# A change to a kernel

A Trainium2 kernel in Tile for eight cores. Each change is traced through the code before it is run; then its result is given, and at the end why.

## The inputs

From the reference program:

~~~python
kernel_name = 'mk_vit_tower_cls_d1_tok_img4096_r4_869221'
~~~

The reference program's inputs, by name, type and shape, before any split over the cores:

~~~text
x: bfloat16 [32, 128, 64, 2]
cls_tok: bfloat16 [1, 1, 1024]
L0_tok_log_dt: bfloat16 [128]
L0_tok_B: bfloat16 [128, 64, 2]
L0_tok_inv_A_real: bfloat16 [128, 64]
L0_tok_A_imag: bfloat16 [128, 64]
L0_attn_Wq: bfloat16 [1024, 1024]
L0_attn_Wk: bfloat16 [256, 1024]
L0_attn_Wv: bfloat16 [256, 1024]
L0_attn_Wo: bfloat16 [1024, 1024]
L0_ffn_w: bfloat16 [1024, 1024]
L0_ffn_b: bfloat16 [1024]
~~~

## The kernel

This version passes the check below.

~~~python
import math
import ml_dtypes
import numpy as np
import concourse.bass as bass
from concourse import mybir
BF = mybir.dt.bfloat16
F32 = mybir.dt.float32
ALU = mybir.AluOpType
ACTF = mybir.ActivationFunctionType
AX = mybir.AxisListType
ALL = ("core_a", "core_b", "hbm")
G8 = [list(range(8))]
MAGIC = 12582912.0
TWO_PI = 6.2831845
NEG = -1.0e30
LV = [float(i) for i in range(16)] + [16.0 * i for i in range(8)] + [128.0 * i for i in range(8)] + [1.0]
NL = len(LV)
def input_shard_spec():
    return {
        "x": (None, ALL, None, None),
        "L0_tok_log_dt": (ALL,),
        "L0_tok_B": (ALL, None, None),
        "L0_tok_inv_A_real": (ALL, None),
        "L0_tok_A_imag": (ALL, None),
        "L0_attn_Wq": (ALL, None),
        "L0_attn_Wk": (ALL, None),
        "L0_attn_Wv": (ALL, None),
        "L0_attn_Wo": (ALL, None),
        "L0_ffn_w": (ALL, None),
    }
def _rope_tables():
    DH = 32
    inv_freq = (1.0 / np.float32(500000.0) ** (np.arange(0, DH, 2, dtype=np.float32) / np.float32(DH))).astype(np.float32)
    wavelen = 2.0 * math.pi / inv_freq
    cut_lo, cut_hi = 2048 / 4.0, 2048 / 1.0
    inv2 = np.where(wavelen > cut_hi, inv_freq / 32.0, inv_freq)
    smooth = (2048 / wavelen - 1.0) / (4.0 - 1.0)
    smoothed = (1.0 - smooth) * inv2 / 32.0 + smooth * inv2
    med = ~(wavelen < cut_hi) & ~(wavelen > cut_lo)
    inv2 = np.where(med, smoothed, inv2).astype(np.float32)
    pos = np.arange(1, 129, dtype=np.float32)
    fr = pos[None, :] * inv2[:, None]
    emb = np.concatenate([fr, fr], axis=0)
    return np.tile(np.cos(emb), (4, 1)), np.tile(np.sin(emb), (4, 1))
def _constants():
    p = np.arange(128)
    ident = np.eye(128, dtype=np.float32)
    q, k = np.meshgrid(p, p, indexing="ij")
    mask = np.where(k <= q, 0.0, NEG).astype(np.float32)
    cos, sin = _rope_tables()
    R = np.zeros((128, 128), np.float32)
    for a in range(4):
        for d in range(16):
            R[32 * a + d, 32 * a + d + 16] = -1.0
            R[32 * a + d + 16, 32 * a + d] = 1.0
    rot = R.T
    vm = np.zeros((2, 128, 128), np.float32)
    sel = np.zeros((2, 128, 128), np.float32)
    for j in range(2):
        for a in range(4):
            vm[j, 32 * a + j, 32 * a:32 * a + 32] = 1.0
            sel[j, 32 * a + j, :] = 1.0
    mean = np.full((128, 128), 1.0 / 1024.0, np.float32)
    blocks = [mask, cos, sin, rot, vm[0], vm[1], vm[0].T, vm[1].T, sel[0], sel[1], mean]
    cb = np.concatenate(blocks, axis=1).astype(ml_dtypes.bfloat16)
    sgn = np.where(p < 64, 1.0, -1.0).astype(np.float32)
    cf = np.zeros((128, 64), np.float32)
    cf[:, :NL] = np.array(LV, np.float32)[None, :]
    cf[:, 40] = sgn
    cf[:, 41] = math.pi / 2
    cf[:, 42] = -MAGIC
    cf[:, 43] = 1.0
    cf[:, 44] = 1.0e-5
    c1 = np.concatenate([ident.astype(ml_dtypes.bfloat16), cf.view(ml_dtypes.bfloat16)], axis=1)
    return c1, cb
def kernel(tc, ins, outs):
    nc = tc.nc
    out = outs[0]
    idn_np, cb_np = _constants()
    idn_d = nc.inline_tensor(idn_np, name="c_ident")
    cb_d = nc.inline_tensor(cb_np, name="c_bf")
    V, S, T, P, Y = nc.vector, nc.scalar, nc.tensor, nc.gpsimd, nc.sync
    mm = T.matmul
    with tc.sbuf_pool(name="sb", bufs=1) as sb, tc.sbuf_pool(name="wk", bufs=2) as wk, \
            tc.sbuf_pool(name="rawp", bufs=3) as rawp, \
            tc.psum_pool(name="ps", bufs=2) as ps:
        def acc(name, dt=F32, n=512, p=128, tag="m"):
            return ps.tile([p, n], dt, name=name, tag=tag, bufs=4 if tag == "t" else 2)
        S.preload_act_table_set("natural_log_exp_and_others")
        ldt = sb.tile([128, 16], BF, name="ldt")
        S.dma_start(out=ldt[:], in_=ins["L0_tok_log_dt"][:].rearrange("(o h) -> o h", o=1).broadcast_to([128, 16]))
        prm = sb.tile([16, 256], BF, name="prm")
        Y.dma_start(out=prm[:, 0:64], in_=ins["L0_tok_inv_A_real"][:, :])
        c1 = sb.tile([128, 256], BF, name="c1")
        Y.dma_start(out=c1[:], in_=idn_d[:, :])
        cf = c1[:, 128:256].bitcast(F32)
        idn = c1[:, 0:128]
        S.dma_start(out=prm[:, 64:128], in_=ins["L0_tok_A_imag"][:, :])
        S.dma_start(out=prm[:, 128:256], in_=ins["L0_tok_B"][:, :, :].rearrange("h n s -> h (n s)"))
        xs = sb.tile([128, 4, 128], BF, name="xs")
        Y.dma_start(out=xs[:], in_=ins["x"][:, :, :, :].rearrange("(t c) h n s -> (c h) t (n s)", t=4))
        wa = sb.tile([128, 1024], BF, name="wa", tag="wa")
        Y.dma_start(out=wa[:], in_=ins["L0_attn_Wq"][:, :])
        wb = sb.tile([64, 1024], BF, name="wb")
        P.dma_start(out=wb[0:32, :], in_=ins["L0_attn_Wk"][:, :])
        P.dma_start(out=wb[32:64, :], in_=ins["L0_attn_Wv"][:, :])
        wo = sb.tile([128, 1024], BF, name="wo", tag="wo")
        Y.dma_start(out=wo[:], in_=ins["L0_attn_Wo"][:, :])
        wf = sb.tile([128, 1024], BF, name="wf", tag="wf")
        Y.dma_start(out=wf[:], in_=ins["L0_ffn_w"][:, :])
        cb = sb.tile([128, 11 * 128], BF, name="cb")
        Y.dma_start(out=cb[:], in_=cb_d[:, :])
        cls = sb.tile([1, 1024], BF, name="cls")
        Y.dma_start(out=cls[:], in_=ins["cls_tok"][0, :, :])
        bB = sb.tile([128, 1024], BF, name="bB")
        Y.dma_start(out=bB[:], in_=ins["L0_ffn_b"][:].rearrange("(o f) -> o f", o=1).broadcast_to([128, 1024]))
        def cbk(i):
            return cb[:, i * 128:(i + 1) * 128]
        MASK, COS, SIN, ROT, VM, BD, SEL, MEAN = cbk(0), cbk(1), cbk(2), cbk(3), [cbk(4), cbk(5)], [cbk(6), cbk(7)], [cbk(8), cbk(9)], cbk(10)
        SGN, HPI, NMAG, ONE, EPS = (cf[:, 40 + i:41 + i] for i in range(5))
        sw = sb.tile([128, 48, 32], BF, name="sw")
        rw = sb.tile([128, 48, 8, 32], BF, name="rw")
        so = sb.tile([128, 8, 128], BF, name="so")
        ro = sb.tile([128, 8, 8, 128], BF, name="ro")
        sf = sb.tile([128, 8, 128], BF, name="sf")
        rf = sb.tile([128, 8, 8, 128], BF, name="rf")
        sh = sb.tile([128, 8, 512], BF, name="sh", tag="B8")
        rh = sb.tile([128, 8, 512], BF, name="rh")
        og = [nc.dram_tensor(f"ogd{b}", [8, 128, 1024], BF) for b in range(2)]
        ol = [sb.tile([128, 8, 512], BF, name=f"ol{i}") for i in range(2)]
        with tc.collective(replica_groups=G8, shared_outs=[rw[:], ro[:], rf[:], rh[:]] + [o_[:, :, :] for o_ in og] + [o_[:] for o_ in ol], sems=10) as cc:
            sem = cc.sems
            pp = acc("pp", tag="t")
            for i, src in enumerate([prm[:, 0:64], prm[:, 64:128], prm[:, 128:256:2], prm[:, 129:256:2]]):
                for hf in range(2):
                    mm(pp[64 * hf:64 * hf + 64, 16 * i:16 * i + 16], src, idn[0:16, 0:16], start=True, stop=True)
            par = sb.tile([128, 64], F32, name="par")
            V.tensor_copy(par[:], pp[:, 0:64])
            Aim, Br, Bi = par[:, 16:32], par[:, 32:48], par[:, 48:64]
            dt_t = sb.tile([128, 16], F32, name="dt_t")
            S.activation(dt_t[:], ldt[:], ACTF.Exp)
            eA = sb.tile([128, 16], F32, name="eA")
            S.activation(eA[:], par[:, 0:16], ACTF.Exp)
            a_re = sb.tile([128, 16], F32, name="a_re")
            V.scalar_tensor_tensor(a_re[:], eA[:], -1.0, dt_t[:], op0=ALU.mult, op1=ALU.mult)
            fq = sb.tile([128, 16], F32, name="fq")
            V.scalar_tensor_tensor(fq[:], Aim, 1.0 / (2.0 * math.pi), dt_t[:], op0=ALU.mult, op1=ALU.mult)
            Lb = cf[:, 0:NL].unsqueeze(1).broadcast_to([128, 16, NL])
            yt = wk.tile([128, 16, NL], F32, name="yt", tag="scs")
            V.tensor_tensor(yt[:], fq[:].unsqueeze(2).broadcast_to([128, 16, NL]), Lb, op=ALU.mult)
            rt = wk.tile([128, 16, NL], F32, name="rt", tag="ri")
            V.tensor_scalar(rt[:], yt[:], MAGIC, MAGIC, op0=ALU.add, op1=ALU.subtract)
            V.tensor_tensor(yt[:], yt[:], rt[:], op=ALU.subtract)
            ab = wk.tile([128, 16, NL], F32, name="ab", tag="scs")
            V.scalar_tensor_tensor(ab[:], yt[:], -1.0, yt[:], op0=ALU.mult, op1=ALU.max)
            ar = wk.tile([128, 16, NL], F32, name="ar", tag="ri")
            P.tensor_tensor(ar[:], a_re[:].unsqueeze(2).broadcast_to([128, 16, NL]), Lb, op=ALU.mult)
            E = wk.tile([128, 16, NL], F32, name="E", tag="xq")
            S.activation(E[:], ar[:], ACTF.Exp)
            Pt = sb.tile([128, 16, 16], F32, name="Pt")
            Qt = sb.tile([128, 16, 16], F32, name="Qt")
            Rt = sb.tile([128, 16, 17], F32, name="Rt")
            It = sb.tile([128, 16, 17], F32, name="It")
            lo, hi = slice(0, 64), slice(64, 128)
            S.activation(Rt[:], ab[:, :, 16:33], ACTF.Sin, bias=HPI, scale=-TWO_PI)
            S.activation(It[:], yt[:, :, 16:33], ACTF.Sin, scale=TWO_PI)
            S.activation(Pt[lo], ab[lo, :, 0:16], ACTF.Sin, bias=cf[lo, 41:42], scale=-TWO_PI)
            S.activation(Pt[hi], yt[hi, :, 0:16], ACTF.Sin, scale=TWO_PI)
            S.activation(Qt[lo], yt[lo, :, 0:16], ACTF.Sin, scale=-TWO_PI)
            last_sin = S.activation(Qt[hi], ab[hi, :, 0:16], ACTF.Sin, bias=cf[hi, 41:42], scale=-TWO_PI)
            Rm = sb.tile([128, 16, 17], F32, name="Rm")
            Im = sb.tile([128, 16, 17], F32, name="Im")
            V.tensor_tensor(Rm[:], Rt[:], E[:, :, 16:33], op=ALU.mult)
            V.tensor_tensor(Im[:], It[:], E[:, :, 16:33], op=ALU.mult)
            Pm = sb.tile([128, 16, 16], BF, name="Pm")
            Qm = sb.tile([128, 16, 16], BF, name="Qm")
            P.tensor_tensor(Pm[:], Pt[:], E[:, :, 0:16], op=ALU.mult)
            P.tensor_tensor(Qm[:], Qt[:], E[:, :, 0:16], op=ALU.mult)
            def sm(name):
                return sb.tile([128, 16], F32, name=name)
            d1, d2, rec, u1, u2, qr, qi = (sm(f"sm{i}") for i in range(7))
            P.tensor_tensor(d1[:], eA[:], eA[:], op=ALU.mult)
            P.tensor_tensor(d2[:], Aim, Aim, op=ALU.mult)
            P.tensor_tensor(d1[:], d1[:], d2[:], op=ALU.add)
            V.reciprocal(rec[:], d1[:])
            P.tensor_tensor(u1[:], Bi, Aim, op=ALU.mult)
            P.tensor_tensor(u2[:], Br, eA[:], op=ALU.mult)
            P.tensor_tensor(u1[:], u1[:], u2[:], op=ALU.subtract)
            V.scalar_tensor_tensor(qr[:], u1[:], 2.0, rec[:], op0=ALU.mult, op1=ALU.mult)
            u3, u4 = sm("u3"), sm("u4")
            P.tensor_tensor(u3[:], Bi, eA[:], op=ALU.mult)
            P.tensor_tensor(u4[:], Br, Aim, op=ALU.mult)
            P.tensor_tensor(u3[:], u3[:], u4[:], op=ALU.add)
            V.scalar_tensor_tensor(qi[:], u3[:], -2.0, rec[:], op0=ALU.mult, op1=ALU.mult)
            er, ei = Rm[:, :, 16], Im[:, :, 16]
            g1, g2, g3, g4, Gr, Gi = (sm(f"g{i}") for i in range(6))
            V.scalar_tensor_tensor(g1[:], er, -1.0, qr[:], op0=ALU.add, op1=ALU.mult)
            V.tensor_tensor(g2[:], ei, qi[:], op=ALU.mult)
            V.tensor_tensor(Gr[:], g1[:], g2[:], op=ALU.subtract)
            V.scalar_tensor_tensor(g3[:], er, -1.0, qi[:], op0=ALU.add, op1=ALU.mult)
            V.tensor_tensor(g4[:], ei, qr[:], op=ALU.mult)
            V.tensor_tensor(Gi[:], g3[:], g4[:], op=ALU.add)
            def bc8(t):
                return t[:].unsqueeze(2).broadcast_to([128, 16, 8])
            v1, v2, v3, v4, Vr, Vi = (sb.tile([128, 16, 8], F32, name=f"v{i}") for i in range(6))
            V.tensor_tensor(v1[:], Rm[:, :, 8:16], bc8(Gr), op=ALU.mult)
            V.tensor_tensor(v2[:], Im[:, :, 8:16], bc8(Gi), op=ALU.mult)
            V.tensor_tensor(Vr[:], v1[:], v2[:], op=ALU.subtract)
            V.tensor_tensor(v3[:], Im[:, :, 8:16], bc8(Gr), op=ALU.mult)
            V.tensor_tensor(v4[:], Rm[:, :, 8:16], bc8(Gi), op=ALU.mult)
            V.tensor_tensor(Vi[:], v3[:], v4[:], op=ALU.add)
            cps, cqs = acc("cps", tag="t"), acc("cqs", tag="t")
            for t in range(4):
                cs = slice(128 * t, 128 * t + 128)
                for s in range(2):
                    mm(cps[64 * s:64 * s + 64, cs], xs[:, t, s::2], idn, start=True, stop=True)
                    mm(cqs[64 * s:64 * s + 64, cs], xs[:, t, 1 - s::2], idn, start=True, stop=True)
            CT = sb.tile([128, 16, 32], BF, name="CT", tag="CT")
            CQ = sb.tile([128, 16, 32], BF, name="CQ", tag="CQ")
            V.tensor_scalar(CT[:], cps[:].rearrange("p (c h) -> p h c", h=16), SGN, None, op0=ALU.mult)
            V.tensor_scalar(CQ[:], cqs[:].rearrange("p (c h) -> p h c", h=16), -1.0, None, op0=ALU.mult)
            wac = sb.tile([128, 1024], BF, name="wac", tag="w2a")
            wbc = sb.tile([64, 1024], BF, name="wbc", tag="w2b")
            rs = sb.tile([128, 2], F32, name="rs")
            for i, (src, dst, n) in enumerate([(wa, wac, 128), (wb, wbc, 64)]):
                S.activation(dst[:], src[:], ACTF.Identity, accum_out=rs[0:n, i:i + 1])
                P.tensor_scalar(rs[0:n, i:i + 1], rs[0:n, i:i + 1], -1.0 / 1024.0, None, op0=ALU.mult)
                S.activation(dst[:], src[:], ACTF.Identity, bias=rs[0:n, i:i + 1])
            for hf in range(2):
                tp = acc(f"twq{hf}", BF, 1024, tag="t")
                for k in range(4):
                    kk = 4 * hf + k
                    T.transpose(tp[:, k * 192:k * 192 + 128], wac[:, kk * 128:kk * 128 + 128], idn)
                    T.transpose(tp[:, k * 192 + 128:k * 192 + 192], wbc[:, kk * 128:kk * 128 + 128], idn[0:64, 0:64])
                S.copy(sw[:, 24 * hf:24 * hf + 24, :].rearrange("p k f -> p (k f)"), tp[:, 0:768])
            for i in range(4):
                us = slice(12 * i, 12 * i + 12)
                cc.remote_dma_broadcast_einops(rw[:, us], sw[:, us], remote_sem=sem[0], repeat="R p u d -> S p u R d")
            cc.wait_inc(sem[0], 64, acquire=[rw[:]])
            Re = wk.tile([128, 16, 8, 16], BF, name="Re", tag="hs")
            Ie = wk.tile([128, 16, 8, 16], BF, name="Ie", tag="hs")
            V2 = wk.tile([128, 16, 128], BF, name="V2", tag="xc")
            for g in range(4):
                hs = slice(4 * g, 4 * g + 4)
                S.copy(Re[:, hs], Rm[:, hs, 0:8].unsqueeze(3).broadcast_to([128, 4, 8, 16]))
                S.copy(Ie[:, hs], Im[:, hs, 0:8].unsqueeze(3).broadcast_to([128, 4, 8, 16]))
                Vre = wk.tile([128, 4, 8, 32], BF, name="Vre", tag="ctx")
                Vie = wk.tile([128, 4, 8, 32], BF, name="Vie", tag="ri")
                S.copy(Vre[:], Vr[:, hs].unsqueeze(3).broadcast_to([128, 4, 8, 32]))
                P.tensor_copy(Vie[:], Vi[:, hs].unsqueeze(3).broadcast_to([128, 4, 8, 32]))
                pb = Pm[:, hs].unsqueeze(2).broadcast_to([128, 4, 8, 16])
                qb = Qm[:, hs].unsqueeze(2).broadcast_to([128, 4, 8, 16])
                t1 = wk.tile([128, 4, 8, 16], BF, name="t1", tag="raw")
                t2 = wk.tile([128, 4, 8, 16], BF, name="t2", tag="tc")
                V.tensor_tensor(t1[:], pb, Re[:, hs], op=ALU.mult)
                V.tensor_tensor(t2[:], qb, Ie[:, hs], op=ALU.mult)
                V.tensor_tensor(V2[:, hs].rearrange("p h f -> p (h f)"), t1[:].rearrange("p h b a -> p (h b a)"), t2[:].rearrange("p h b a -> p (h b a)"), op=ALU.add)
                X = sb.tile([128, 4, 8, 32], BF, name="X", tag=f"A8_{g}")
                t3 = wk.tile([128, 4, 8, 32], BF, name="t3", tag="ob")
                t4 = wk.tile([128, 4, 8, 32], BF, name="t4", tag="xT")
                V.tensor_tensor(t3[:], CT[:, hs].unsqueeze(2).broadcast_to([128, 4, 8, 32]), Vre[:], op=ALU.mult)
                V.tensor_tensor(t4[:], CQ[:, hs].unsqueeze(2).broadcast_to([128, 4, 8, 32]), Vie[:], op=ALU.mult)
                V.tensor_tensor(X[:].rearrange("p h b a -> p (h b a)"), t3[:].rearrange("p h b a -> p (h b a)"), t4[:].rearrange("p h b a -> p (h b a)"), op=ALU.add)
                for hp in range(2):
                    kp = ps.tile([128, 512], F32, name="kp", tag="s")
                    for i in range(2):
                        h = 4 * g + 2 * hp + i
                        mm(kp[:, 256 * i:256 * i + 256], V2[:, h], X[:, h % 4].rearrange("p l c -> p (l c)"), start=True, stop=True)
                    h0 = 4 * g + 2 * hp
                    dst = sh[:].rearrange("p S (hl b) -> p hl S b", b=4)[:, h0 * 8:h0 * 8 + 16]
                    srcv = kp[:].rearrange("p (hl S b) -> p hl S b", S=8, b=4)
                    if hp == 0:
                        S.copy(dst, srcv)
                    else:
                        V.tensor_copy(dst, srcv)
            cc.remote_dma_broadcast_einops(rh[:], sh[:], remote_sem=sem[1], rearrange="R p S f -> S p R f")
            cc.wait_inc(sem[1], 16, acquire=[rh[:]])
            ld = S.preload_act_table_set("natural_log_exp_and_others")
            tc.add_manual_dep(ld.ins, last_sin.ins.name, mybir.DependencyInfo(mybir.DependencyClass.NoSync, mybir.DependencyReason.DATA), reason="table")
            state = {"ld": ld}
            def act(*a, **k):
                r = S.activation(*a, **k)
                if state["ld"] is not None:
                    tc.add_manual_dep(r.ins, state["ld"].ins.name, mybir.DependencyInfo(mybir.DependencyClass.NoSync, mybir.DependencyReason.DATA), reason="table")
                return r
            for (src, snd, rcv, sm_i, perm) in ((wo, so, ro, 2, True), (wf, sf, rf, 3, False)):
                if not perm:
                    am = sb.tile([128, 3], F32, name="wam")
                    V.tensor_reduce(am[:, 0:1], wf[:], axis=AX.X, op=ALU.max, apply_absolute_value=True)
                    V.tensor_scalar(am[:, 1:2], am[:, 0:1], 1.0 / 127.0, 1e-8, op0=ALU.mult, op1=ALU.max)
                    V.reciprocal(am[:, 2:3], am[:, 1:2])
                    wq1 = wk.tile([128, 1024], F32, name="wq1", tag="xc")
                    V.tensor_scalar(wq1[:], wf[:], am[:, 2:3], 127.0, op0=ALU.mult, op1=ALU.min)
                    V.tensor_scalar(wq1[:], wq1[:], -128.0, MAGIC, op0=ALU.max, op1=ALU.add)
                    wfq = sb.tile([128, 1024], BF, name="wfq", tag="w2b")
                    V.tensor_scalar(wfq[:], wq1[:], -MAGIC, am[:, 1:2], op0=ALU.add, op1=ALU.mult)
                    src = wfq
                else:
                    wop = sb.tile([128, 2, 4, 4, 32], BF, name="wop", tag="w2a")
                    wv = wo[:].rearrange("p (j a g d) -> p j a g d", j=2, a=4, g=4)
                    for j in range(2):
                        P.tensor_copy(wop[:, j], wv[:, j].rearrange("p a g d -> p g a d"))
                    src = wop[:].rearrange("p j g a d -> p (j g a d)")
                tp = acc(f"two{sm_i}", BF, 1024)
                for k in range(8):
                    s_ap = src[:, k * 128:k * 128 + 128]
                    T.transpose(tp[:, k * 128:k * 128 + 128], s_ap, idn)
                S.copy(snd[:].rearrange("p k f -> p (k f)"), tp[:])
                cc.remote_dma_broadcast_einops(rcv[:], snd[:], remote_sem=sem[sm_i], repeat="R p k f -> S p R k f")
                cc.wait_inc(sem[sm_i], 16, acquire=[rcv[:]])
            def row_stats(src_halves, p, nm):
                st = wk.tile([128, 2, 6], F32, name=f"st{nm}", tag="st")
                for i, s_ in enumerate(src_halves):
                    V.bn_stats(st[0:p, i], s_)
                mv = wk.tile([128, 2], F32, name=f"mv{nm}", tag="mv")
                V.bn_aggr(mv[0:p], st[0:p].rearrange("p a b -> p (a b)"))
                rstd = wk.tile([128, 2], F32, name=f"rstd{nm}", tag="rstd")
                act(rstd[0:p, 0:1], mv[0:p, 1:2], ACTF.Ln, bias=cf[0:p, 44:45])
                act(rstd[0:p, 1:2], rstd[0:p, 0:1], ACTF.Exp, scale=-0.5)
                return mv[0:p, 0:1], rstd[0:p, 1:2]
            mu, rsd = row_stats([cls[:, 0:512], cls[:, 512:1024]], 1, "c")
            clsn = sb.tile([1, 1024], BF, name="clsn")
            V.tensor_scalar(clsn[:], cls[:], mu, rsd, op0=ALU.subtract, op1=ALU.mult)
            ctp = acc("ctp")
            for k in range(8):
                mm(ctp[:, k:k + 1], clsn[:, k * 128:k * 128 + 128], idn[0:1, 0:1], start=True, stop=True)
            xc8 = sb.tile([128, 8], BF, name="xc8")
            V.tensor_copy(xc8[:], ctp[:, 0:8])
            kvp = acc("kvp")
            for j in range(2):
                for k in range(8):
                    mm(kvp[:, j:j + 1], rw[:, 6 * k + 4, 4 * j:4 * j + 4, :].rearrange("p a d -> p (a d)"), xc8[:, k:k + 1], start=(k == 0), stop=(k == 7))
            for j in range(2):
                for k in range(8):
                    mm(kvp[:, 2 + j:3 + j], rw[:, 6 * k + 5, 4 * j:4 * j + 4, :].rearrange("p a d -> p (a d)"), xc8[:, k:k + 1], start=(k == 0), stop=(k == 7))
            kvc = sb.tile([128, 4], F32, name="kvc")
            V.tensor_copy(kvc[:], kvp[:, 0:4])
            vcT = sb.tile([128, 2], BF, name="vcT")
            V.tensor_copy(vcT[:], kvp[:, 2:4])
            vrow = acc("vrow")
            for k in range(8):
                mm(vrow[:, 0:256], xc8[:, k:k + 1].broadcast_to([128, 128]), rw[:, 6 * k + 5].rearrange("p a d -> p (a d)"), start=(k == 0), stop=(k == 7))
            KL, VL = [], []
            for j in range(2):
                kl = sb.tile([128, 128], BF, name=f"KL{j}")
                V.tensor_scalar(kl[:], BD[j], kvc[:, j:j + 1], None, op0=ALU.mult)
                vl = sb.tile([128, 128], BF, name=f"VL{j}")
                V.tensor_tensor(vl[:], vrow[:, j * 128:j * 128 + 128], VM[j], op=ALU.mult)
                KL.append(kl)
                VL.append(vl)
            class Ffn:
                def __init__(self, p, nm):
                    self.p, self.nm = p, nm
                def wo(self, lhs_o, res, i):
                    p, nm = self.p, self.nm
                    if i == 0:
                        self.hp = []
                    hp_ = acc(f"h1{nm}{i}")
                    self.hp.append(hp_)
                    for n_, l in enumerate(lhs_o):
                        mm(hp_[0:p], l, ro[:, 4 * i:4 * i + 4, n_, :], start=(n_ == 0), stop=False)
                    res(hp_, i)
                def quant(self, bias_rows):
                    p, nm, hp_ = self.p, self.nm, self.hp
                    mu, rsd = row_stats([hp_[0][0:p], hp_[1][0:p]], p, nm)
                    h1 = self.h1 = wk.tile([128, 1024], F32, name=f"hs{nm}", tag="hs")
                    xc = wk.tile([128, 1024], F32, name=f"xc{nm}", tag="xc")
                    for i in range(2):
                        hsl = slice(512 * i, 512 * i + 512)
                        V.tensor_scalar(xc[0:p, hsl], hp_[i][0:p], mu, None, op0=ALU.subtract)
                    sc = self.sc = wk.tile([128, 4], F32, name=f"sc{nm}", tag="sc")
                    V.tensor_reduce(sc[0:p, 0:1], xc[0:p], axis=AX.X, op=ALU.max, apply_absolute_value=True)
                    V.tensor_scalar(sc[0:p, 0:1], sc[0:p, 0:1], rsd, 1.0 / 127.0, op0=ALU.mult, op1=ALU.mult)
                    V.tensor_scalar(sc[0:p, 1:2], sc[0:p, 0:1], 1e-8, None, op0=ALU.max)
                    V.reciprocal(sc[0:p, 2:3], sc[0:p, 1:2])
                    V.tensor_tensor(sc[0:p, 3:4], sc[0:p, 2:3], rsd, op=ALU.mult)
                    xq = self.xq = wk.tile([128, 1024], BF, name=f"xq{nm}", tag="xq")
                    for i in range(2):
                        hsl = slice(512 * i, 512 * i + 512)
                        V.tensor_scalar(xc[0:p, hsl], xc[0:p, hsl], sc[0:p, 3:4], 127.0, op0=ALU.mult, op1=ALU.min)
                        V.tensor_scalar(xc[0:p, hsl], xc[0:p, hsl], -128.0, MAGIC, op0=ALU.max, op1=ALU.add)
                        act(xq[0:p, hsl], xc[0:p, hsl], ACTF.Identity, bias=cf[0:p, 42:43])
                    for i in range(2):
                        hsl = slice(512 * i, 512 * i + 512)
                        act(h1[0:p, hsl], hp_[i][0:p], ACTF.Identity)
                    P.tensor_tensor(h1[0:p], h1[0:p], bias_rows, op=ALU.add)
                def tq(self):
                    p, nm, xq = self.p, self.nm, self.xq
                    xT = self.xT = wk.tile([128, 8, 128], BF, name=f"xT{nm}", tag="xT")
                    if p == 128:
                        for i in range(2):
                            tq = acc(f"tq{nm}{i}", BF, 1024, tag="t")
                            for k in range(4):
                                kk = 4 * i + k
                                T.transpose(tq[:, k * 128:k * 128 + 128], xq[:, kk * 128:kk * 128 + 128], idn)
                            if i == 0:
                                act(xT[:, 0:4].rearrange("p k f -> p (k f)"), tq[:, 0:512], ACTF.Identity)
                            else:
                                V.tensor_copy(xT[:, 4:8].rearrange("p k f -> p (k f)"), tq[:, 0:512])
                    else:
                        tq = acc(f"tq{nm}", tag="t")
                        for k in range(8):
                            mm(tq[:, k:k + 1], xq[0:1, k * 128:k * 128 + 128], idn[0:1, 0:1], start=True, stop=True)
                        V.tensor_copy(xT[:, :, 0], tq[:, 0:8])
                def f(self, out_t, i):
                    p, nm = self.p, self.nm
                    hsl = slice(512 * i, 512 * i + 512)
                    fp_ = acc(f"fp{nm}{i}", tag="t")
                    for k in range(8):
                        mm(fp_[0:p], self.xT[:, k, 0:p], rf[:, 4 * i:4 * i + 4, k, :], start=(k == 0), stop=(k == 7))
                    V.scalar_tensor_tensor(out_t[0:p, hsl], fp_[0:p], self.sc[0:p, 1:2], self.h1[0:p, hsl], op0=ALU.mult, op1=ALU.add)
            hv = rh[:].rearrange("p r (h l b) -> p (r h) l b", l=8, b=4)
            cosr = sb.tile([128, 4, 128], BF, name="cosr", tag="CT")
            sinr = sb.tile([128, 4, 128], BF, name="sinr", tag="CQ")
            rc = sb.tile([128, 4], F32, name="rc")
            sqs = []
            for i in range(4):
                q_ = sb.tile([128, 128, 2, 4], BF, name="sq", tag=f"A8_{i}")
                sqs.append(q_)
                h_ = hv[:, :, 2 * i:2 * i + 2, :].rearrange("p t l b -> p t (l b)")
                o_ = q_[:].rearrange("p t l b -> p t (l b)")
                if i % 2 == 0:
                    V.tensor_tensor(o_, h_, h_, op=ALU.mult)
                else:
                    act(o_, h_, ACTF.Square)
            rstd = sb.tile([128, 512], F32, name="rstd1", tag="wa")
            def stats():
                mean_ps, msq_ps = acc("meanp", tag="s"), acc("msqp", tag="s")
                for l in range(8):
                    mm(mean_ps[:], MEAN, hv[:, :, l, :].rearrange("p t b -> p b t"), start=(l == 0), stop=(l == 7))
                for l in range(8):
                    mm(msq_ps[:], MEAN, sqs[l // 2][:, :, l % 2, :].rearrange("p t b -> p b t"), start=(l == 0), stop=(l == 7))
                m2 = wk.tile([128, 512], F32, name="m2", tag="scs")
                act(m2[:], mean_ps[:], ACTF.Square)
                var = wk.tile([128, 512], F32, name="var", tag="scs")
                V.scalar_tensor_tensor(var[:], m2[:], -1.0, msq_ps[:], op0=ALU.mult, op1=ALU.add)
                V.tensor_scalar(var[:], var[:], 0.0, 1e-5, op0=ALU.max, op1=ALU.add)
                act(m2[:], var[:], ACTF.Ln)
                act(rstd[:], m2[:], ACTF.Exp, scale=-0.5)
                r3 = rstd[:].rearrange("p (b t) -> p b t", b=4)
                V.tensor_tensor(cosr[:], r3, COS.unsqueeze(1).broadcast_to([128, 4, 128]), op=ALU.mult)
                V.tensor_tensor(sinr[:], r3, SIN.unsqueeze(1).broadcast_to([128, 4, 128]), op=ALU.mult)
            def rcols():
                rc_ps = acc("rcps", tag="s")
                for b in range(4):
                    mm(rc_ps[:, b:b + 1], rstd[0:1, b * 128:b * 128 + 128], cf[0:1, 43:44], start=True, stop=True)
                V.tensor_copy(rc[:], rc_ps[:, 0:4])
            Qs = sb.tile([128, 8, 512], BF, name="Qs", tag="B8")
            Ks = sb.tile([128, 2, 512], BF, name="Ks", tag="wo")
            Vs = sb.tile([128, 4, 256], BF, name="Vs", tag="wf")
            pend = []
            def flush_rope(n=0):
                while len(pend) > n:
                    raw, dst, nm = pend.pop(0)
                    pr = acc(f"pr{nm}", tag="t")
                    mm(pr[:], ROT, raw[:], start=True, stop=True)
                    tc1 = wk.tile([128, 512], BF, name=f"tc{nm}", tag="tc")
                    P.tensor_tensor(tc1[:], raw[:], cosr[:].rearrange("p b t -> p (b t)"), op=ALU.mult)
                    ts1 = wk.tile([128, 512], BF, name=f"ts{nm}", tag="ts")
                    V.tensor_tensor(ts1[:], pr[:], sinr[:].rearrange("p b t -> p (b t)"), op=ALU.mult)
                    V.tensor_tensor(dst, tc1[:], ts1[:], op=ALU.add)
            def proj(wsel, dst, nm):
                pq = acc(f"pq{nm}")
                for k in range(8):
                    mm(pq[:], wsel(k), hv[:, :, k, :].rearrange("p t b -> p b t"), start=(k == 0), stop=(k == 7))
                raw = rawp.tile([128, 512], BF, name=f"raw{nm}", tag="raw")
                act(raw[:], pq[:], ACTF.Identity)
                pend.append((raw, dst, nm))
            def proj_q(j, g):
                proj(lambda k: rw[:, 6 * k + g, 4 * j:4 * j + 4, :].rearrange("p a d -> p (a d)"), Qs[:, 4 * j + g, :], f"q{j}{g}")
            def proj_k(j):
                proj(lambda k: rw[:, 6 * k + 4, 4 * j:4 * j + 4, :].rearrange("p a d -> p (a d)"), Ks[:, j, :], f"k{j}")
            def proj_v(b):
                pv = acc(f"pv{b}", tag="t")
                for k in range(8):
                    mm(pv[:, 0:256], hv[:, :, k, b], rw[:, 6 * k + 5].rearrange("p a d -> p (a d)"), start=(k == 0), stop=(k == 7))
                act(Vs[:, b], pv[:, 0:256], ACTF.Identity, scale=rc[:, b:b + 1])
            nmq = []
            for i in range(2):
                t_ = sb.tile([128, 4, 128], BF, name=f"nmq{i}")
                P.memset(t_[:], 0.0)
                nmq.append(t_)
            ones32 = sb.tile([128, 32], BF, name="ones32")
            P.memset(ones32[:], 1.0)
            SC = 1.0 / math.sqrt(32.0)
            def bsl(b):
                return slice(b * 128, b * 128 + 128)
            spn = [0]
            def sp(b, j, a0):
                sps = []
                for a in (a0, a0 + 1):
                    s_ = ps.tile([128, 512], F32, name="sp", tag="s")
                    sps.append(s_)
                for g in range(4):
                    for a, s_ in zip((a0, a0 + 1), sps):
                        r32 = slice(32 * a, 32 * a + 32)
                        mm(s_[:, g * 128:g * 128 + 128], Qs[r32, 4 * j + g, bsl(b)], Ks[r32, j, bsl(b)], start=True, stop=True)
                spn[0] += 1
                ms = sb.tile([128, 2, 4, 128], BF, name="ms", tag=f"A8_{2 + spn[0] % 2}")
                mc = sb.tile([128, 2, 4, 128], BF, name="mc", tag=f"A8_{spn[0] % 2}")
                for i, s_ in enumerate(sps):
                    act(mc[:, i].rearrange("p g k -> p (g k)"), s_[:], ACTF.Identity)
                    P.affine_select(ms[:, i], mc[:, i], pattern=[[0, 4], [-1, 128]], compare_op=ALU.is_ge, fill=NEG, base=0, channel_multiplier=1)
                mh = wk.tile([128, 2, 4, 64], BF, name="mh", tag="tc")
                V.tensor_tensor(mh[:], ms[:, :, :, 0:64], ms[:, :, :, 64:128], op=ALU.max)
                for i, a in enumerate((a0, a0 + 1)):
                    V.tensor_reduce(nmq[b % 2][:, :, 32 * a + j], mh[:, i], axis=AX.X, op=ALU.max, negate=True)
            NM, EC = [None] * 4, [None] * 4
            def nmx(b):
                nq = nmq[b % 2]
                scp = acc("scp", tag="s")
                for j in range(2):
                    mm(scp[:], KL[j][:], Qs[:, 4 * j:4 * j + 4, bsl(b)], start=(j == 0), stop=(j == 1))
                scs = wk.tile([128, 512], F32, name="scs")
                act(scs[:], scp[:], ACTF.Identity)
                nmp = acc("nmp", BF, 1024, tag="s")
                for g in range(4):
                    T.transpose(nmp[:, g * 128:g * 128 + 128], nq[:, g, :], idn)
                nm = NM[b] = wk.tile([128, 512], BF, name="nm")
                V.scalar_tensor_tensor(nm[:], scs[:], -1.0, nmp[:, 0:512], op0=ALU.mult, op1=ALU.min)
                P.tensor_tensor(scs[:], scs[:], nm[:], op=ALU.add)
                ec = EC[b] = wk.tile([128, 512], BF, name="ec")
                act(ec[:], scs[:], ACTF.Exp, scale=SC)
            PM = {}
            CTX = [None] * 4
            def st(b, j):
                sts, pts = [], []
                for a in range(4):
                    r32 = slice(32 * a, 32 * a + 32)
                    s_ = ps.tile([128, 512], F32, name="stp", tag="t", bufs=4)
                    mm(s_[:], Ks[r32, j, bsl(b)], Qs[r32, 4 * j:4 * j + 4, bsl(b)], start=True, stop=False)
                    sts.append(s_)
                for a in range(4):
                    r32 = slice(32 * a, 32 * a + 32)
                    mm(sts[a][:], SEL[j][r32, :], NM[b][r32, :], start=False, stop=True)
                for a in range(4):
                    pt = rawp.tile([128, 4, 128], BF, name="pt", tag="pt")
                    act(pt[:].rearrange("p g q -> p (g q)"), sts[a][:], ACTF.Exp, scale=SC)
                    pm_ = wk.tile([128, 4, 128], BF, name=f"pm{a}")
                    P.affine_select(pm_[:], pt[:], pattern=[[0, 4], [1, 128]], compare_op=ALU.is_ge, fill=0.0, base=0, channel_multiplier=-1)
                    pts.append(pm_)
                PM[b, j] = pts
            def pv_(b, j):
                pts, ec = PM[b, j], EC[b]
                if j == 0:
                    CTX[b] = wk.tile([128, 2, 512], BF, name="ctx")
                su = acc("su", tag="t")
                cx = acc("cx", tag="t")
                for a in range(4):
                    mm(su[32 * a:32 * a + 32, :], ones32[:], pts[a][:].rearrange("p g q -> p (g q)"), start=True, stop=False)
                mm(su[:], VM[j], ec[:], start=False, stop=True)
                for a in range(4):
                    kv = 4 * j + a
                    mm(cx[32 * a:32 * a + 32, :], Vs[:, b, kv * 32:kv * 32 + 32], pts[a][:].rearrange("p g q -> p (g q)"), start=True, stop=False)
                mm(cx[:], VL[j][:], ec[:], start=False, stop=True)
                ri = wk.tile([128, 512], F32, name="ri")
                act(ri[:], su[:], ACTF.Ln)
                act(ri[:], ri[:], ACTF.Exp, scale=-1.0)
                V.tensor_tensor(CTX[b][:, j], cx[:], ri[:], op=ALU.mult)
            FF = {}
            def wo_(b, i):
                def res_b(pt, i, b=b):
                    for l in range(4):
                        mm(pt[:, l * 128:l * 128 + 128], hv[:, :, 4 * i + l, b], idn, start=False, stop=(l == 3))
                if i == 0:
                    FF[b] = Ffn(128, f"b{b}")
                ctx = CTX[b]
                FF[b].wo([ctx[:, n_ // 4, (n_ % 4) * 128:(n_ % 4) * 128 + 128] for n_ in range(8)], res_b, i)
                if i == 1:
                    FF[b].quant(bB[:])
            OB = {}
            def ff_(b, i):
                if i == 0:
                    OB[b] = wk.tile([128, 1024], BF, name="ob")
                ob = OB[b]
                FF[b].f(ob, i)
                if b < 2:
                    if i == 1:
                        o_ = og[b]
                        cc.remote_dma_broadcast_einops(o_[:, :, :], ob[:], remote_sem=sem[4 + b], repeat="R p f -> S R p f")
                        cc.wait_inc(sem[4 + b], 16, acquire=[o_[:, :, :]] + ([rw[:]] if b == 0 else []))
                        for r in range(8):
                            Y.dma_start(out=out[4 * r + b, 1:129, :], in_=o_[r, :, :])
                else:
                    cs = slice(512 * i, 512 * i + 512)
                    dst = ol[i][:] if b == 3 else rw[:].rearrange("p u r d -> p (u r d)")[:, 4096 * i:4096 * i + 4096].rearrange("p (r f) -> p r f", r=8)
                    k = 6 + 2 * (b - 2) + i
                    cc.remote_dma_broadcast_einops(dst, ob[:, cs], remote_sem=sem[k], repeat="R p f -> S p R f")
                    cc.wait_inc(sem[k], 16, acquire=[dst])
                    for hf in range(2):
                        eng = S if hf == 1 and b == 3 else Y
                        eng.dma_start(out=out[16 * hf + b:16 * hf + 16:4, 1:129, cs].rearrange("r p f -> p r f"), in_=dst[:, 4 * hf:4 * hf + 4, :])
            def cls_a(i):
                def res_c(pt, i):
                    mm(pt[0:1], idn[0:1, 0:1], cls[:, 512 * i:512 * i + 512], start=False, stop=True)
                if i == 0:
                    FF["c"] = Ffn(1, "c")
                FF["c"].wo([vcT[:, n_ // 4:n_ // 4 + 1] for n_ in range(8)], res_c, i)
                if i == 1:
                    FF["c"].quant(bB[0:1])
            clso = sb.tile([128, 1024], BF, name="clso", tag="w2a")
            def cls_b(i):
                if i == 0:
                    FF["c"].tq()
                FF["c"].f(clso, i)
                if i == 1:
                    Y.dma_start(out=out[:, 0:1, :].rearrange("c o f -> o c f"), in_=clso[0:1].unsqueeze(1).broadcast_to([1, 32, 1024]))
            with tc.manual_schedule(engines={mybir.EngineType.PE}):
                proj_k(0)
                proj_q(0, 0)
                stats()
                proj_q(0, 1)
                flush_rope(1)
                proj_q(0, 2)
                rcols()
                flush_rope(1)
                proj_q(0, 3)
                flush_rope(1)
                proj_k(1)
                flush_rope(1)
                proj_q(1, 0)
                sp(0, 0, 0)
                flush_rope(1)
                proj_q(1, 1)
                sp(0, 0, 2)
                flush_rope(1)
                proj_q(1, 2)
                sp(1, 0, 0)
                flush_rope(1)
                proj_q(1, 3)
                sp(1, 0, 2)
                flush_rope(1)
                proj_v(0)
                flush_rope(0)
                cls_a(0)
                sp(0, 1, 0)
                proj_v(1)
                sp(0, 1, 2)
                cls_a(1)
                nmx(0)
                proj_v(2)
                sp(1, 1, 0)
                st(0, 0)
                proj_v(3)
                sp(1, 1, 2)
                cls_b(0)
                st(0, 1)
                nmx(1)
                cls_b(1)
                pv_(0, 0)
                st(1, 0)
                pv_(0, 1)
                for b in range(4):
                    wo_(b, 0)
                    if b == 3:
                        wo_(b, 1)
                    if b < 3:
                        if b < 2:
                            sp(b + 2, 0, 0)
                        wo_(b, 1)
                        if b < 2:
                            sp(b + 2, 0, 2)
                        pv_(b + 1, 0)
                        st(b + 1, 1)
                        if b < 2:
                            sp(b + 2, 1, 0)
                            sp(b + 2, 1, 2)
                        pv_(b + 1, 1)
                    FF[b].tq()
                    ff_(b, 0)
                    if b < 2:
                        nmx(b + 2)
                    ff_(b, 1)
                    if b < 2:
                        st(b + 2, 0)
~~~

## The check

Each version is built for the chip and then run in the instruction-level simulator with its race detector on. The run must end, and the outputs must be finite and agree with the reference within bounds. A version can fail by a data race, a semaphore race, a deadlock, NaN or inf, wrong values, a read of memory that it has not written, or a refusal by the build. The simulator fills memory that was never written with NaN and refuses most reads of bytes that still belong to an earlier tile. Tile gives a tile its slot at its first write; tiles of one tag take their slots in the order in which the code first writes them, while other ready work may be reordered; a deadlock over slots is found when the kernel is built.

## Change 1, to the kernel above

~~~diff
--- before.py
+++ after.py
@@ -383,9 +383,10 @@
                     for i in range(2):
                         hsl = slice(512 * i, 512 * i + 512)
                         act(h1[0:p, hsl], hp_[i][0:p], ACTF.Identity)
-                    P.tensor_tensor(h1[0:p], h1[0:p], bias_rows, op=ALU.add)
+                    self.bias_rows = bias_rows
                 def tq(self):
                     p, nm, xq = self.p, self.nm, self.xq
+                    P.tensor_tensor(self.h1[0:p], self.h1[0:p], self.bias_rows, op=ALU.add)
                     xT = self.xT = wk.tile([128, 8, 128], BF, name=f"xT{nm}", tag="xT")
                     if p == 128:
                         for i in range(2):
@@ -505,22 +506,24 @@
                 V.tensor_tensor(mh[:], ms[:, :, :, 0:64], ms[:, :, :, 64:128], op=ALU.max)
                 for i, a in enumerate((a0, a0 + 1)):
                     V.tensor_reduce(nmq[b % 2][:, :, 32 * a + j], mh[:, i], axis=AX.X, op=ALU.max, negate=True)
-            NM, EC = [None] * 4, [None] * 4
-            def nmx(b):
+            NM, EC = {}, {}
+            def nmx(b, js=(0, 1)):
                 nq = nmq[b % 2]
                 scp = acc("scp", tag="s")
-                for j in range(2):
-                    mm(scp[:], KL[j][:], Qs[:, 4 * j:4 * j + 4, bsl(b)], start=(j == 0), stop=(j == 1))
+                for j in js:
+                    mm(scp[:], KL[j][:], Qs[:, 4 * j:4 * j + 4, bsl(b)], start=(j == js[0]), stop=(j == js[-1]))
                 scs = wk.tile([128, 512], F32, name="scs")
                 act(scs[:], scp[:], ACTF.Identity)
                 nmp = acc("nmp", BF, 1024, tag="s")
                 for g in range(4):
                     T.transpose(nmp[:, g * 128:g * 128 + 128], nq[:, g, :], idn)
-                nm = NM[b] = wk.tile([128, 512], BF, name="nm")
+                nm = wk.tile([128, 512], BF, name="nm")
                 V.scalar_tensor_tensor(nm[:], scs[:], -1.0, nmp[:, 0:512], op0=ALU.mult, op1=ALU.min)
                 P.tensor_tensor(scs[:], scs[:], nm[:], op=ALU.add)
-                ec = EC[b] = wk.tile([128, 512], BF, name="ec")
+                ec = wk.tile([128, 512], BF, name="ec")
                 act(ec[:], scs[:], ACTF.Exp, scale=SC)
+                for j in js:
+                    NM[b, j], EC[b, j] = nm, ec
             PM = {}
             CTX = [None] * 4
             def st(b, j):
@@ -532,7 +535,7 @@
                     sts.append(s_)
                 for a in range(4):
                     r32 = slice(32 * a, 32 * a + 32)
-                    mm(sts[a][:], SEL[j][r32, :], NM[b][r32, :], start=False, stop=True)
+                    mm(sts[a][:], SEL[j][r32, :], NM[b, j][r32, :], start=False, stop=True)
                 for a in range(4):
                     pt = rawp.tile([128, 4, 128], BF, name="pt", tag="pt")
                     act(pt[:].rearrange("p g q -> p (g q)"), sts[a][:], ACTF.Exp, scale=SC)
@@ -541,7 +544,7 @@
                     pts.append(pm_)
                 PM[b, j] = pts
             def pv_(b, j):
-                pts, ec = PM[b, j], EC[b]
+                pts, ec = PM[b, j], EC[b, j]
                 if j == 0:
                     CTX[b] = wk.tile([128, 2, 512], BF, name="ctx")
                 su = acc("su", tag="t")
@@ -566,8 +569,6 @@
                     FF[b] = Ffn(128, f"b{b}")
                 ctx = CTX[b]
                 FF[b].wo([ctx[:, n_ // 4, (n_ % 4) * 128:(n_ % 4) * 128 + 128] for n_ in range(8)], res_b, i)
-                if i == 1:
-                    FF[b].quant(bB[:])
             OB = {}
             def ff_(b, i):
                 if i == 0:
@@ -596,12 +597,8 @@
                 if i == 0:
                     FF["c"] = Ffn(1, "c")
                 FF["c"].wo([vcT[:, n_ // 4:n_ // 4 + 1] for n_ in range(8)], res_c, i)
-                if i == 1:
-                    FF["c"].quant(bB[0:1])
             clso = sb.tile([128, 1024], BF, name="clso", tag="w2a")
             def cls_b(i):
-                if i == 0:
-                    FF["c"].tq()
                 FF["c"].f(clso, i)
                 if i == 1:
                     Y.dma_start(out=out[:, 0:1, :].rearrange("c o f -> o c f"), in_=clso[0:1].unsqueeze(1).broadcast_to([1, 32, 1024]))
@@ -617,59 +614,63 @@
                 proj_q(0, 3)
                 flush_rope(1)
                 proj_k(1)
+                sp(0, 0, 0)
                 flush_rope(1)
                 proj_q(1, 0)
-                sp(0, 0, 0)
+                sp(0, 0, 2)
                 flush_rope(1)
                 proj_q(1, 1)
-                sp(0, 0, 2)
+                sp(1, 0, 0)
+                nmx(0, (0,))
                 flush_rope(1)
                 proj_q(1, 2)
-                sp(1, 0, 0)
+                sp(1, 0, 2)
+                st(0, 0)
                 flush_rope(1)
                 proj_q(1, 3)
-                sp(1, 0, 2)
                 flush_rope(1)
                 proj_v(0)
                 flush_rope(0)
+                proj_v(1)
+                pv_(0, 0)
+                sp(0, 1, 0)
                 cls_a(0)
-                sp(0, 1, 0)
-                proj_v(1)
                 sp(0, 1, 2)
                 cls_a(1)
-                nmx(0)
                 proj_v(2)
+                nmx(0, (1,))
+                proj_v(3)
                 sp(1, 1, 0)
-                st(0, 0)
-                proj_v(3)
+                st(0, 1)
                 sp(1, 1, 2)
-                cls_b(0)
-                st(0, 1)
+                FF["c"].quant(bB[0:1])
                 nmx(1)
-                cls_b(1)
-                pv_(0, 0)
-                st(1, 0)
                 pv_(0, 1)
+                FF["c"].tq()
                 for b in range(4):
                     wo_(b, 0)
+                    if b < 3:
+                        st(b + 1, 0)
+                    wo_(b, 1)
                     if b == 3:
-                        wo_(b, 1)
+                        FF[b].quant(bB[:])
+                    if b < 2:
+                        sp(b + 2, 0, 0)
+                    cls_b(0) if b == 0 else ff_(b - 1, 0)
+                    if b < 2:
+                        sp(b + 2, 0, 2)
                     if b < 3:
-                        if b < 2:
-                            sp(b + 2, 0, 0)
-                        wo_(b, 1)
-                        if b < 2:
-                            sp(b + 2, 0, 2)
                         pv_(b + 1, 0)
                         st(b + 1, 1)
-                        if b < 2:
-                            sp(b + 2, 1, 0)
-                            sp(b + 2, 1, 2)
+                        FF[b].quant(bB[:])
+                    cls_b(1) if b == 0 else ff_(b - 1, 1)
+                    if b < 2:
+                        sp(b + 2, 1, 0)
+                        sp(b + 2, 1, 2)
+                    if b < 3:
                         pv_(b + 1, 1)
                     FF[b].tq()
-                    ff_(b, 0)
                     if b < 2:
                         nmx(b + 2)
-                    ff_(b, 1)
-                    if b < 2:
-                        st(b + 2, 0)
+                ff_(3, 0)
+                ff_(3, 1)
~~~

### Trace

1. The hunks in order.
 - `quant`/`tq`: the `P.tensor_tensor` bias add on `h1` (tag `hs`) moves from the end of `quant` to the start of `tq`, through `self.bias_rows`.
 - `nmx(b, js)`: `scp` (PSUM tag `s`) sums only the listed j; `NM` and `EC` become dicts keyed (b, j); one extra `nm`, `ec` and `scs` tile is made for b=0.
 - `st` and `pv_`: they read `NM[b, j]` and `EC[b, j]`.
 - `wo_`, `cls_a`, `cls_b`: the calls to `quant` and `tq` leave these functions.
 - Schedule, first part: `sp(0,0,0)` moves up to directly after `proj_k(1)`; the other `sp`, `nmx`, `st`, `pv_` calls also move up. This touches `Qs` (tag `B8`), `Ks`, `nmq`, and PSUM `s`, `t` and `m`.
 - Schedule, loop: `ff_` of b-1 is interleaved into trip b; `quant` and `tq` are called explicitly; `ff_(3, ·)` follows the loop.

2. Bias add. `self.h1` is written by `act(h1[0:p, hsl], ...)` in `quant`. The add is in `tq`, and `f` reads `self.h1`. For "c": `quant(bB[0:1])`, then `tq()`, then `cls_b(0)`. For b<3: `quant(bB[:])` inside `if b < 3`, `FF[b].tq()` at the end of the trip, and `ff_(b, 0)` in the next trip. For b=3: `quant` after `wo_(3,1)`, then `tq`, then `ff_(3,0)`. Each add comes once and before its reader. Operands are in SBUF, so GpSimd may read them.

3. `nmx` split: do the other half's rows hold junk? With js=(0,), `KL[0]` has nonzero columns only at 32a, so row 32a+1 of `scp` is 0. `nmq[0]` was cleared by `P.memset(t_[:], 0.0)`, so row 32a+1 of `nmp` is 0 before `sp(0,1,·)` writes it. Then nm=0 and ec=exp(0)=1, finite. `SEL[0]`, `VM[0]` and `VL[0]` have nonzero entries only in rows 32a, so these rows count for nothing. With js=(1,), row 32a has scs=0 and nm=min(0, nmp), so ec is at most 1. This is masked by `VM[1]` too. Closed. The start and stop flags with a one-element js give start and stop on the single matmul.

4. Slots of `nm` and `ec`, 2 each. First writes: nmx(0,(0,)), nmx(0,(1,)), nmx(1), nmx(2), nmx(3). The third needs the first free: `st(0,0)` and `pv_(0,0)` are both earlier on PE. The fourth, at the end of trip 0, needs the second free: `st(0,1)` and `pv_(0,1)` are before the loop. The fifth, at the end of trip 1, needs the third: `st(1,0)`, `pv_(1,0)`, `st(1,1)` and `pv_(1,1)` are all in trip 0. No cycle.

5. Slots of `pm{a}`, 2 each: st(0,0), st(0,1), then st(1,0) in trip 0 after `pv_(0,0)`; st(1,1) after `pv_(0,1)`; st(2,0) in trip 1 after `pv_(1,0)`; st(3,0) in trip 2 after `pv_(2,0)`. Closed.

6. PSUM `m`, 2 banks. `cls_a(0)` and `cls_a(1)` hold both until `FF["c"].quant`. Between them the PE runs `sp`, `proj_v`, `nmx`, `st`, which use `s` and `t` only. `wo_(0,0)` follows `quant`. In the loop the two `h1b` tiles are held until `quant(b)`, and only `s` and `t` are used meanwhile. Closed.

7. Slots of `hs` and `sc`, 2 each: c, b0, b1, b2, b3. b1's `quant` in trip 1 needs c done: `cls_b(1)` is in trip 0. b2 needs b0: `ff_(0,1)` is in trip 1. b3 needs b1: `ff_(1,1)` is in trip 2. `xT` follows the same order. No deadlock.

8. Rope queue against the moved `sp`. `proj` only appends, `pend.append((raw, dst, nm))`; the write into `Qs` or `Ks` is `V.tensor_tensor(dst, tc1[:], ts1[:], op=ALU.add)` in `flush_rope`, which stops at `while len(pend) > n`. By hand:
 - `proj_k(0)`, `proj_q(0,0)`, `proj_q(0,1)`: [k0, q00, q01]; `flush_rope(1)` writes k0 and q00, leaving [q01].
 - `proj_q(0,2)`, `flush_rope(1)`: writes q01, leaving [q02].
 - `proj_q(0,3)`, `flush_rope(1)`: writes q02, leaving [q03].
 - `proj_k(1)`: [q03, k1].
 - `sp(0, 0, 0)` is now called here, before the next `flush_rope(1)`.

9. Does `sp(0,0,0)` need q03? Its loop is `for g in range(4)` with `Qs[r32, 4 * j + g, bsl(b)]`. At j=0, g=3 this is `Qs[0:32, 3, 0:128]` and `Qs[32:64, 3, 0:128]`. The only writer of `Qs[:, 3, :]` is the flush of q03, whose `dst` is `Qs[:, 4 * j + g, :]` with j=0, g=3. That flush is emitted after `sp(0,0,0)`. Before the change the order was `proj_k(1)`, `flush_rope(1)`, `proj_q(1,0)`, `sp(0,0,0)`, so q03 had been written.

10. Can dependency tracking mend the order? A read emitted before its write yields only a write-after-read edge: the later add waits for the matmul. PE is moreover held to program order by `tc.manual_schedule(engines={mybir.EngineType.PE})`. So on every schedule the matmul reads first.

11. What do the bytes hold? `Qs` is `[128, 8, 512]` with `tag="B8"`, in `sb` with bufs=1, shared with `sh`, also `[128, 8, 512]` BF. `Qs` gets its slot at its first write, that of q00. Bytes of `Qs[:, 3, :]`, at 3072 to 4095 of each partition's slot, were last written as `sh` by the `S.copy`/`V.tensor_copy` evacuations. They still belong to the earlier tile. The simulator refuses such a read; no finite result is reached.

12. Remaining `sp` calls. `sp(0,0,2)` comes after that flush and after `proj_q(1,0)`: q03 is written, pend is [k1, q10], and it reads only j=0. `sp(1,0,·)` also reads only j=0. `nmx(0,(0,))` reads `Qs[:, 0:4]`, complete by then. `sp(0,1,0)` and `nmx(0,(1,))` come after `flush_rope(0)`. `pv_(0,0)` reads `Vs[:, 0]` after `proj_v(0)`. Only the one call is too early.

13. Weighing: the split of `nmx`, the slots and the deferred `quant`/`tq` all close. The single fault is certain on every schedule: `sp(0,0,0)` multiplies `Qs[:, 3, 0:128]` before the rope add of q03 writes it, while the bytes belong to `sh`. The forecast is a refused read of memory holding another tile's data, at the fourth g of the first `sp`.

Verdict before the run: it reads memory that it has not written, or goes out of bounds (chance of passing: 3 in 100).

### Result

The version read memory that it had not written, or went out of bounds.

~~~text
concourse.bass_interp.WorkerFailure: Worker process crashed during simulation: 1 (exit code 1), 2 (exit code 1), 3 (exit code 1), 4 (exit code 1), 5 (exit code 1), 6 (exit code 1), 7 (exit code 1), 8 (exit code 1)
Worker 1 raised RuntimeError: Attempt to read data for sbuf tensor Qs_523 (id: 125) accessed memory that's potentially conflicting with
- sh_138 (line 127, id: 23)
(The other workers' errors are in this exception's `raised`, and on stderr.)
~~~

## Trying a fix

Steps 8 to 11 found this fault: the refused read of Qs_523 (id 125) is `sp(0, 0, 0)` reaching `Qs[r32, 3, bsl(0)]`, whose tag `B8` slot still holds sh_138 (id 23, line 127). The repair must run the flush of q03 before that call.

~~~diff
--- before.py
+++ after.py
@@ -615,6 +615,6 @@
                 flush_rope(1)
                 proj_k(1)
+                flush_rope(1)
                 sp(0, 0, 0)
-                flush_rope(1)
                 proj_q(1, 0)
                 sp(0, 0, 2)
~~~

With [q03, k1] pending, `flush_rope(1)` now writes q03 before `sp(0, 0, 0)` reads `Qs[:, 0:4]`; k1 is not needed at j=0. The call still comes ahead of `proj_q(1, 0)`, as the change intended. The order of `sp` calls, and so of the `A8` and `s` tiles, stays the same. The `nm`, `ec`, `pm`, `hs` and `xT` slots close on recount. What remains is a race or deadlock in the interleaved loop that the early stop hid. Chance of passing: 90 in 100.

The patched version passed the check.

The run confirms that popping q03 before `sp(0, 0, 0)` clears the refused read, and no further fault showed in the simulator; the patched version was not run on a chip. The patch cures the order by swapping two printed lines. It gives up one thing: the first `sp` no longer precedes the `ROT` matmul of q03. No other `sp` call needs mending.

## Why change 1 failed

The rule comes from the code: a head of `Qs` is readable only after its entry is popped from `pend`, and `flush_rope(1)` always leaves the newest entry. Before the change, the flush after `proj_k(1)` stood ahead of `sp(0, 0, 0)` and popped q03.

On hardware (not run) the matmul would take old `sh` bytes as q03, and the `nmq` maxima for g=3 would be built from them. By the code those maxima only shift the exponents, and the shift cancels between `su` and `cx`, so the outputs need not show the fault short of overflow or underflow.

The trace in hindsight. Steps 8 to 11 decided it. The message confirms the tensor pair but gives no index; index 3 rests on the queue count. Step 12's order for the later `sp` calls recounts correctly, and the patched version runs them in that order. The passing run also bears out, in the simulator, the closures on the split `nmx`, the slots and the deferred `quant` and `tq`, which the repair leaves alone. Step 1 is wrong in one detail: not every other call moves up, since `st(1, 0)`, for one, moves down into the loop's first trip, where step 5 places it. Nothing in the verdict rests on that.

To carry over. When a consumer moves earlier past a deferred-write queue such as `flush_rope(1)`, list the entries still pending at its new place and check every index the consumer reads against them.
